# A change to a kernel

A Trainium2 kernel in raw Bass. Each change is traced through the code before it is run; then its result is given, and at the end why.

## The inputs

From the reference program:

~~~python
kernel_name = 'mk_cond_seq_d2_seqx_r4_787b85'
~~~

The reference program's inputs, by name, type and shape:

~~~text
x: float32 [2, 1024, 288]
cond_1152: float32 [2, 288]
L0_cond_W_qkv: float32 [288, 864]
L0_cond_b_qkv: float32 [864]
L0_cond_W_proj: float32 [288, 288]
L0_cond_b_proj: float32 [288]
L0_cond_W_fc1: float32 [288, 1152]
L0_cond_b_fc1: float32 [1152]
L0_cond_W_fc2: float32 [1152, 288]
L0_cond_b_fc2: float32 [288]
L0_cond_W_ada: float32 [288, 1728]
L0_cond_b_ada: float32 [1728]
L1_cond_w_adaln: float32 [288, 1728]
L1_cond_b_adaln: float32 [1728]
L1_cond_w_qkv: float32 [288, 864]
L1_cond_b_qkv: float32 [864]
L1_cond_w_proj: float32 [288, 288]
L1_cond_b_proj: float32 [288]
L1_cond_w_gate: float32 [288, 4]
L1_cond_w1: float32 [4, 288, 1152]
L1_cond_b1: float32 [4, 1152]
L1_cond_w2: float32 [4, 1152, 288]
L1_cond_b2: float32 [4, 288]
~~~

## The kernel

This version passes the check below. Parts that the changes do not touch are left out, as marked.

~~~python
from contextlib import ExitStack
import concourse.bass as bass
from concourse import mybir
ACT = mybir.ActivationFunctionType
ALU = mybir.AluOpType
AX_X = mybir.AxisListType.X
F32 = mybir.dt.float32
F32R = mybir.dt.float32r
BF16 = mybir.dt.bfloat16
ds = bass.ds
P = 128
B, SEQ, C, H = 2, 1024, 288, 16
D = C // H
FF = 4 * C
E = 4
TOKENS = B * SEQ
TILES = TOKENS // P
FULL = C // P
REST = C - FULL * P
KC = FULL + 1
NF = FF // P
BLK = 512
TPB = BLK // P
NBLK = TOKENS // BLK
HALVES = SEQ // BLK
EPS = 1e-6
SCALE = float(D) ** -0.5
HG = 4
GPB = H // HG
GROUPS = B * GPB
KT = SEQ // P
PARTS = ((0, 0), (1, 0), (0, 1))
I32 = mybir.dt.int32
U32 = mybir.dt.uint32
EBLK = 256
ETILES = EBLK // P
SLOTS_PER_E = TOKENS
TOP_K = 2
EBLOCKS = TOP_K * TOKENS // EBLK + E - 1
DEAD_BLOCKS = EBLOCKS - TOP_K * TOKENS // EBLK
SLOT_ROWS = E * SLOTS_PER_E + DEAD_BLOCKS * EBLK
CW_AT, FLAG_AT, ID_AT = C, C + E, C + E + 1
ROW = C + E + 2
CE = C + E
STACK = len(PARTS) * REST
W_LO = slice(REST, 2 * REST)
H_LO = slice(2 * REST, STACK)
HI, LO, STK = 0, FULL, 2 * FULL
SLOT = 2 * FULL + 1
PASSES = [(k + FULL * wp, k + FULL * hp, P) for k in range(FULL) for wp, hp in PARTS] + [(STK, STK, STACK)]
CX = C + STACK - REST
CHUNK = [(0, P), (P, P), (2 * P, STACK)]
# ... lines 53 to 57 left out
CHUNK_HEADS = P // D
# ... lines 59 to 68 left out
def load_chunks(eng, dst, src, sem):
    for k in range(FULL):
        eng.dma_start(dst(k)[:], src[k * P:(k + 1) * P]).then_inc(sem, 16)
    for n in range(len(PARTS)):
        eng.dma_start(dst(FULL)[n * REST:(n + 1) * REST], src[FULL * P:C]).then_inc(sem, 16)
# ... lines 74 to 86 stand in the diff
        nc.all_engine_barrier()
    def sem(name):
# ... lines 89 to 129 stand in the diff
        gate_out = sem("gate_out")
        block = ctx.enter_context(nc.Block())
        @block.sync
        def _(sp):
            for b in range(B):
# ... lines 135 to 146 stand in the diff
            nc.gpsimd.memset(T.ident[:], 0.0).then_inc(ident0, 1)
            pool.wait_ge(ident0, 1)
            nc.gpsimd.affine_select(out=T.ident[:], in_=T.ident[:], compare_op=ALU.not_equal, fill=1.0, base=0,
# ... lines 150 to 162 left out
            nc.gpsimd.tensor_copy(T.sel_parts[:], both[:]).then_inc(sel_ready, 1)
# ... lines 164 to 238 stand in the diff
class Steps:
    def __init__(self, sem):
        self.sem, self.n = sem, 0
# ... lines 242 to 245 left out
class Norm:
    def __init__(self, sb, sem):
        self.stats = sb("bn_stats", [P, TPB, 6], F32)
        self.mv = sb("mean_var", [P, TPB, 2], F32)
        self.veps = sb("var_eps", [P, TPB], F32)
        self.std = sb("std", [P, TPB], F32)
        self.rstd = sb("rstd", [P, TPB], F32)
        self.shift = sb("shift", [P, TPB], F32)
        self.xn = sb("x_normed", [P, TPB, C], F32)
        self.h = sb("h_mod", [P, KC, BLK], F32)
        self.steps = sem("norm_steps")
        self.passed = sem("waits_passed")
        self.var_ready = sem("var_ready")
        self.std_ready = sem("std_ready")
        self.shift_ready = sem("shift_ready")
        self.xn_ready = sem("xn_ready")
        self.xt_ready = sem("xt_ready")
        self.h_ready = sem("h_ready")
        self.hi_ready = sem("hi_ready")
        self.parts_ready = sem("parts_ready")
def norm_variance(nc, dve, N, X, i):
    for t in range(TPB):
        last = nc.vector.bn_stats(N.stats[:, t, :], X[:, ds(i * TPB + t, 1), 0:C].rearrange("p o c -> p (o c)"))
    last.then_inc(N.steps, 1)
    wait_alone(dve, N.steps, i * 3 + 1, N.passed)
    for t in range(TPB):
        last = nc.vector.bn_aggr(N.mv[:, t, :], N.stats[:, t, :])
    last.then_inc(N.steps, 1)
    dve.wait_ge(N.steps, i * 3 + 2)
    nc.vector.tensor_scalar(N.veps[:], N.mv[:, :, 1], EPS, None, ALU.add).then_inc(N.var_ready, 1)
def norm_scales(nc, dve, N, i):
    dve.wait_ge(N.std_ready, i + 1)
    nc.vector.reciprocal(N.rstd[:], N.std[:]).then_inc(N.steps, 1)
    dve.wait_ge(N.steps, i * 3 + 3)
    nc.vector.scalar_tensor_tensor(out=N.shift[:], in0=N.mv[:, :, 0], scalar=-1.0, in1=N.rstd[:],
                                   op0=ALU.mult, op1=ALU.mult).then_inc(N.shift_ready, 1)
def norm_apply(nc, act, N, X, i):
    act.wait_ge(N.shift_ready, i + 1)
    act.wait_ge(N.xt_ready, (i + 1) * KC)
    for t in range(TPB):
# ... lines 286 to 302 stand in the diff
    act.wait_ge(N.var_ready, i + 1)
    nc.scalar.activation(N.std[:], N.veps[:], ACT.Sqrt).then_inc(N.std_ready, 1)
def norm_modulate(nc, act, N, mod, which, psT, b, hT, i):
    def high(j):
        act.wait_ge(N.h_ready, (i + 1) * KC + j + 1)
        nc.scalar.activation(hT(*part_places(j)[0]), N.h[0:CHUNK[j][1], j, :], ACT.Copy).then_inc(N.hi_ready, 1)
    for j, (_, r) in enumerate(CHUNK):
        act.wait_ge(N.xt_ready, (i + 1) * KC + j + 1)
        act.wait_ge(N.parts_ready, i * KC + j + 1)
        nc.scalar.activation(N.h[0:r, j, :], psT[j][0:r, :], ACT.Identity, scale=mod[0:r, which + 1, j, b],
                             bias=mod[0:r, which, j, b]).then_inc(N.h_ready, 1)
# ... lines 314 to 318 left out
def norm_low(nc, dve, N, hT, i):
    for j in range(KC):
        (hi, _), (lo, rows) = part_places(j)
        dve.wait_ge(N.hi_ready, i * KC + j + 1)
        nc.vector.tensor_tensor(hT(lo, rows), N.h[rows, j, :], hT(hi, rows).bitcast(F32), ALU.subtract
# ... lines 324 to 334 stand in the diff
    with eng.Fori(0, NBLK - 1) as i:
# ... lines 336 to 340 left out
def load_group(eng, T, g, Q, K, sem):
    for i in range(2):
        for n, (q, k) in enumerate(zip(Q_TERMS, K_TERMS)):
            rows = slice(i * LANES + n * D, i * LANES + (n + 1) * D)
            heads = T.qk_scr[g].rearrange("w t (p i d) n -> w t i d p n", p=PAIRS, i=2)
            for half in range(HALVES):
                eng.dma_start(Q[rows, half, :, :].bitcast(F32), heads[0, q, i, :, :, half * BLK:(half + 1) * BLK]
# ... lines 348 to 354 stand in the diff
        bqk = sb("b_qk", [CHUNK_HEADS * D, QK_CHUNKS], F32)
        bv = sb("b_v", [P, C], F32)
        N = Norm(sb, sem)
        hT = sb("hT_parts", [P, SLOT, 2 * BLK], F32R)
        parts = [sb(f"qk_parts{c}", [CHUNK_HEADS * D, 2, BLK], F32R) for c in range(QK_CHUNKS)]
        psT = banks("xT", KC)
        psQ = banks("qk", QK_BANKS)
        psV = banks("v", 2)
        b_in = sem("b_in")
        whi_ready = sem("whi_ready")
        w_ready = sem("w_ready")
# ... lines 366 to 378 left out
        def _(sp):
            for c in range(QK_CHUNKS):
                r = chunk_rows(c)
# ... lines 382 to 387 stand in the diff
                    for c in range(QK_CHUNKS):
                        sp.wait_ge(low_ready, i * QK_CHUNKS + c + 1)
                        for r0, r, qk, hg, off in chunk_pieces(c):
                            dst = T.qk_scr[b * GPB + hg, qk, :, off:off + r, ds(half * BLK, BLK)]
# ... lines 392 to 408 left out
        def _(act):
# ... lines 410 to 417 stand in the diff
                if more:
                    norm_root(nc, act, N, i + 1)
                for c in range(QK_CHUNKS):
# ... lines 421 to 423 left out
                    nc.scalar.activation(parts[c][0:r, 0, :], psQ[c % QK_BANKS][0:r, :], ACT.Identity,
                                         bias=bqk[0:r, c:c + 1]).then_inc(high_ready, 1)
                    if more and c == 1:
                        norm_apply(nc, act, N, T.X, i + 1)
                if more:
                    norm_modulate(nc, act, N, T.mod[l], 0, psT, entry(i + 1), hT_of(i + 1), i + 1)
            over_blocks(act, body)
        @block.vector
# ... lines 432 to 442 stand in the diff
                for c in range(QK_CHUNKS):
# ... lines 444 to 452 left out
                for t in range(TPB):
# ... lines 454 to 456 left out
                    nc.vector.tensor_tensor(dst, psV[t % 2][:, 0:C].rearrange("p (g j d) -> p g j d", g=GPB, j=HG),
                                            bv[:].rearrange("p (g j d) -> p g j d", g=GPB, j=HG),
                                            ALU.add).then_inc(v_out, 1)
                    if more and t == 2:
                        norm_low(nc, dve, N, hT_of(i + 1), i + 1)
            over_blocks(dve, body)
# ... lines 463 to 469 stand in the diff
                for c in range(QK_CHUNKS):
                    r = chunk_rows(c)
                    c0 = c * CHUNK_HEADS * D
                    if c >= QK_BANKS:
                        pe.wait_ge(low_ready, i * QK_CHUNKS + c - QK_BANKS + 1)
                    for n, (ws, hs, rows) in enumerate(PASSES):
                        if c == 0 and n % len(PARTS) == 0:
                            pe.wait_ge(N.parts_ready, (i + 1) * KC + n // len(PARTS) + 1)
# ... lines 478 to 492 left out
UNITS = HG * TPB
# ... lines 494 to 497 left out
    span, n = divmod(q, UNITS)
# ... lines 499 to 507 left out
    span, rest = divmod(st + TURN_LEAD, KT)
    return span if rest == 0 and 0 < span < SPANS else None
def span_behind(st, lag):
    span, rest = divmod(st - lag, KT)
    return span - 1 if rest == 0 and span > 0 else None
def ring_counts():
# ... lines 514 to 521 left out
    for st in range(STEPS):
# ... lines 523 to 529 left out
        if (span := span_behind(st, SPREAD_LAG)) is not None:
            n += 1
            divided[span] = n
    divided[SPANS - 1] = n + 1
# ... lines 534 to 540 stand in the diff
        negm = [sb(f"neg_max{half}", [P, UNITS], F32) for half in range(HALVES)]
        mrow = sb("neg_max_rows", [UNITS, 2, P], F32R)
        OZ = [sb(f"OZ{s}", [P, BLK], F32) for s in range(HALVES)]
        sums = [sb(f"sums{s}", [P, HG * BLK // P], F32) for s in range(HALVES)]
# ... lines 545 to 547 left out
        last = sb("last_inverse", [P, BLK], F32)
# ... lines 549 to 555 left out
        psS = banks("scores", 3)
# ... lines 557 to 578 left out
        piece_split = sem("piece_split")
# ... lines 580 to 585 stand in the diff
                return psS[(HG * min(st, TAIL) + n) % 3][:]
            return psM[st % 2][:, 1, :]
        block = ctx.enter_context(nc.Block())
# ... lines 589 to 742 left out
        def _(act):
            def finish(span):
                act.wait_ge(pv_done, (span + 1) * KT)
# ... lines 746 to 751 stand in the diff
                for n, j in enumerate(head_order(st)):
                    act.wait_ge(scores_ready, HG * st + n + 1)
                    nc.scalar.activation(PR[st % 2][:, j, :], score_bank(st, n), ACT.Exp, scale=SCALE
# ... lines 755 to 759 left out
        def _(dve):
            ring = 0
            def reduce(q):
# ... lines 763 to 765 left out
                dve.wait_ge(ring_ready, ring + 1)
# ... lines 767 to 773 stand in the diff
                if span:
                    dve.wait_ge(m_loaded[(span - 1) % HALVES], 64 * ((span - 1) // HALVES + 1))
                nc.vector.tensor_copy(mrow[:, 0, :], turn).then_inc(mhi_ready, 1)
                dve.wait_ge(mhi_ready, span + 1)
                last = nc.vector.tensor_tensor(mrow[:, 1, :], turn, mrow[:, 0, :].bitcast(F32), ALU.subtract)
                last.then_inc(ring_read, 1)
                ring += 1
            def recip(span):
                g, half = divmod(span, HALVES)
                dve.wait_ge(sums_in[half], 16 * g + 16)
                nc.vector.reciprocal(full[:], sums[half][:]).then_inc(inverted, 1)
# ... lines 785 to 789 left out
            def divide(span):
# ... lines 791 to 793 left out
                nc.vector.tensor_tensor(T.O[:, g, half * BLK:(half + 1) * BLK], OZ[half][:], psM[ring % 2][:, 0, :],
                                        ALU.mult).then_inc(ring_read, 1)
                ring += 1
            def last_divide(span):
                g, half = divmod(span, HALVES)
                dve.wait_ge(ring_ready, ring + 1)
                nc.vector.reciprocal(last[:], psM[ring % 2][:, 0, :]).then_inc(last_inverse, 1)
                dve.wait_ge(last_inverse, 1)
                nc.vector.tensor_tensor(T.O[:, g, half * BLK:(half + 1) * BLK], OZ[half][:], last[:], ALU.mult
                                        ).then_inc(ring_read, 1)
# ... lines 804 to 815 stand in the diff
                    divide(span)
            last_divide(SPANS - 1)
        @block.tensor
        def _(pe):
# ... lines 820 to 844 left out
            def spread(span):
# ... lines 846 to 871 left out
            def weigh(st):
                span, k = divmod(st, KT)
                g = span // HALVES
                if k == 0 and span:
                    pe.wait_ge(oz_ready, span)
                pe.wait_ge(exp_done, HG * (st + 1))
                for j in range(HG):
                    last = nc.tensor.matmul(psO[32 * j:32 * j + 32, :], T.V[:, g, k, 32 * j:32 * j + 32],
                                            PR[st % 2][:, j, :], start=(k == 0), stop=(k == KT - 1),
                                            tile_position=(0, 32 * j))
                last.then_inc(pv_done, 1)
# ... lines 883 to 892 stand in the diff
                if units:
                    max_half(units[0], 0)
# ... lines 895 to 908 stand in the diff
                    spread(span)
            weigh(STEPS - 1)
# ... lines 911 to 914 left out
def project_stage(nc, T, l, W):
    with ExitStack() as ctx:
        sb, banks, sem = scopes(nc, ctx, f"proj{l}")
        N = Norm(sb, sem)
        psT = banks("xT", KC)
# ... lines 920 to 930 left out
        def _(sp):
            sp.dma_start(T.w1[:, 0:STK, :].bitcast(F32), T.w1_scr[E, :, 0:STK, :]).then_inc(weights_in, 16)
# ... lines 933 to 986 left out
def mlp_stage(nc, T, l, W, following):
    with ExitStack() as ctx:
        sb, banks, sem = scopes(nc, ctx, f"mlp{l}")
# ... lines 990 to 1003 left out
        blank = sb("blank_rows", [P, ETILES, ROW], F32)
# ... lines 1005 to 1014 left out
        updated = sem("updated")
        next_in = sem("next_in")
# ... lines 1017 to 1030 stand in the diff
            sp.wait_ge(next_in, 16 * CHUNK_LOADS)
        @block.gpsimd
        def _(pool):
            nc.gpsimd.memset(blank[:], 0.0).then_inc(blank_zero, 1)
# ... lines 1035 to 1038 left out
        def _(act):
            for k in range(NBLK * NF):
                act.wait_ge(h_ready, k + 1)
                if k >= RING:
# ... lines 1043 to 1048 stand in the diff
                last = nc.vector.tensor_tensor(gb2[:, b, :], T.gate[l][:, 1, b, :], b2[:], ALU.mult)
            last.then_inc(biased, 1)
            def gated(i):
                dve.wait_ge(used, (i + 1) * NF)
                if i:
                    dve.wait_ge(updated, i)
                for t in range(TPB):
                    nc.vector.tensor_tensor(upd[:, t, :], psY[(i * TPB + t) % YB][:, 0:C], T.gate[l][:, 1, i // HALVES, :],
                                            ALU.mult).then_inc(y_read, 1)
            def add(i):
# ... lines 1059 to 1061 left out
                nc.vector.tensor_tensor(x, x, upd[:], ALU.add).then_inc(updated, 1)
            for k in range(NBLK * NF):
# ... lines 1064 to 1070 left out
                                        ALU.subtract).then_inc(parts_ready, 1)
                if i and f == 1:
# ... lines 1073 to 1078 stand in the diff
                    for t in range(TPB):
# ... lines 1080 to 1085 stand in the diff
        def _(pe):
# ... lines 1087 to 1114 left out
def experts_stage(nc, T, own, scope, l, W, out):
# ... lines 1116 to 1118 left out
    with ExitStack() as ctx:
        sb, banks, sem = scopes(nc, ctx, f"experts{l}")
        NG = len(ROUTED)
        RING, LAG, XG = 3, 2, 4
        GT = max(n for _, n in ROUTED)
# ... lines 1124 to 1138 left out
        xn = sb("x_normed", [P, 2, C], F32)
        ones = sb("ones", [P, P], F32)
# ... lines 1141 to 1144 left out
        stats = rt("bn_stats", [P, GT, 6], F32)
        mv = rt("mean_var", [P, GT, 2], F32)
        veps = rt("var_eps", [P, GT], F32)
        std = rt("std", [P, GT], F32)
        rstd = rt("rstd", [P, GT], F32)
# ... lines 1150 to 1173 left out
        slots = rt("slots", [P, TILES, TOP_K], U32)
# ... lines 1175 to 1193 left out
        psT = banks("turned", 2)
        psL = banks("logits", 1)[0]
        psC = banks("counts", 1)[0]
# ... lines 1197 to 1205 left out
        var_ready = sem("var_ready")
        std_ready = sem("std_ready")
        xn_ready = sem("xn_ready")
        scaled = sem("scaled")
# ... lines 1210 to 1254 left out
            def scales(i):
                n = ROUTED[i][1]
                dve.wait_ge(std_ready, i + 1)
                nc.vector.reciprocal(rstd[:, 0:n], std[:, 0:n]).then_inc(norm_steps, 1)
                dve.wait_ge(norm_steps, 4 * i + 3)
                nc.vector.scalar_tensor_tensor(out=nshift[:, 0:n], in0=mv[:, 0:n, 0], scalar=-1.0, in1=rstd[:, 0:n],
                                               op0=ALU.mult, op1=ALU.mult).then_inc(norm_steps, 1)
# ... lines 1262 to 1338 left out
                seen["slots", i] = route(nc.vector.tensor_copy(slots[:, j0:j0 + n], slots_f[:, 0:n]))
# ... lines 1340 to 1372 left out
                seen["rows"] = route(nc.vector.scalar_tensor_tensor(out=row_of[:], in0=eb[:], scalar=float(SLOTS_PER_E),
                                                                    in1=off[:], op0=ALU.mult, op1=ALU.add))
# ... lines 1375 to 1538 left out
            def root(i):
                n = ROUTED[i][1]
                act.wait_ge(var_ready, i + 1)
                nc.scalar.activation(std[:, 0:n], veps[:, 0:n], ACT.Sqrt).then_inc(std_ready, 1)
# ... lines 1543 to 1582 left out
        def _(pe):
# ... lines 1584 to 1615 left out
            def turn_rows(b):
# ... lines 1617 to 1625 left out
                for t in range(ETILES):
                    for n in range(len(PARTS)):
                        last = nc.tensor.matmul(psT[1][n * REST:(n + 1) * REST, t * P:(t + 1) * P],
                                                x[:, t, FULL * P:C], T.ident[:], start=True, stop=True,
                                                tile_position=(0, n * REST))
# ... lines 1631 to 1676 left out
class Layer:
    def __init__(self, A, prefix, w_ada, b_ada, w_qkv, w_proj, w1, b1, w2, b2):
        self.w_ada, self.b_ada = A[prefix + w_ada], A[prefix + b_ada]
        self.w_qkv, self.b_qkv = A[prefix + w_qkv], A[prefix + "b_qkv"]
        self.w_proj, self.b_proj = A[prefix + w_proj], A[prefix + "b_proj"]
        self.w1, self.b1, self.w2, self.b2 = (A[prefix + n] for n in (w1, b1, w2, b2))
        if len(self.w1.shape) == 2:
            self.w1 = self.w1.rearrange("(o c) n -> o c n", o=1)
            self.b1 = self.b1.rearrange("(o c) -> o c", o=1)
            self.w2 = self.w2.rearrange("(o c) n -> o c n", o=1)
            self.b2 = self.b2.rearrange("(o c) -> o c", o=1)
def program(nc, A, out):
    layers = [Layer(A, "L0_cond_", "W_ada", "b_ada", "W_qkv", "W_proj", "W_fc1", "b_fc1", "W_fc2", "b_fc2"),
              Layer(A, "L1_cond_", "w_adaln", "b_adaln", "w_qkv", "w_proj", "w1", "b1", "w2", "b2")]
    layers[1].w_gate = A["L1_cond_w_gate"]
    with ExitStack() as ctx:
        sb = lambda name, shape, dt: ctx.enter_context(nc.sbuf_tensor(name, shape, dt))
        T = Shared()
        T.X = sb("X", [P, TILES, CE], F32)
        T.route = sb("router_constants", [P, 2, B, E], F32)
        T.ident = sb("ident", [P, P], F32)
        T.mod = [sb(f"mod{l}", [P, 4, KC, B], F32) for l in range(2)]
        T.gate = [sb(f"gate{l}", [P, 2, B, C], F32) for l in range(2)]
# ... lines 1700 to 1705 stand in the diff
        T.w1_scr = nc.dram_tensor("w1_parts", (E + 1, P, SLOT, FF), F32).ap()
        T.w2_scr = nc.dram_tensor("w2_parts", (E + 1, P, 2, NF, C), F32).ap()
# ... lines 1708 to 1725 stand in the diff
                    experts_stage(nc, T, own, scope, l, W, out)
                    continue
# ... lines 1728 to 1753 left out
~~~

## The check

Each version is built for the chip and then run in the instruction-level simulator with its race detector on. The run must end, and the outputs must be finite and agree with the reference within bounds. A version can fail by a data race, a semaphore race, a deadlock, NaN or inf, wrong values, a read of memory that it has not written, or a refusal by the build. The simulator fills memory that was never written with NaN and refuses most reads of bytes that still belong to an earlier tile.

## Change 1, to the kernel above

~~~diff
--- before.py
+++ after.py
@@ -74,13 +74,13 @@
 CHUNK_LOADS = FULL + len(PARTS)
 def row(ap, n):
     return ap.rearrange("(o c) -> o c", o=1).broadcast_to([n, ap.shape[0]])
-def scopes(nc, ctx, stage):
+def scopes(nc, ctx, stage, extra=()):
     def sb(name, shape, dt):
         return ctx.enter_context(nc.sbuf_tensor(f"{stage}_{name}", shape, dt))
     def banks(name, n, width=1):
         shape = [P, 512] if width == 1 else [P, width, 512]
         return [ctx.enter_context(nc.psum_tensor(f"{stage}_{name}{i}", shape, F32)) for i in range(n)]
-    sems = []
+    sems = list(extra)
     @ctx.callback
     def _():
         nc.clear_and_free_semaphores(sems)
@@ -89,41 +89,98 @@
         sems.append(nc.alloc_semaphore(name=f"{stage}_{name}"))
         return sems[-1]
     return sb, banks, sem
-def modulation(nc, T, x, cond, layers):
+CK = C // 3
+NK = C // CK
+NA = P // 32
+AW = 6 * C // NA
+MOD_PARTS = (0, 1, 3, 4)
+def ada_rows(nc, ps, sc, w, j, n):
+    r = CK + 1 if j == 0 else CK
+    return nc.tensor.matmul(ps[32 * n:32 * n + B, 0:AW], sc[0:r, j, :], w[0:r, j, n * AW:(n + 1) * AW],
+                            start=(j == 0), stop=(j == NK - 1), tile_position=(0, 32 * n))
+def ada_columns(nc, T, psT, arow, n):
+    for j, (c0, r) in enumerate(CHUNK):
+        at = slice((j * 4 + n) * B, (j * 4 + n + 1) * B)
+        a0 = MOD_PARTS[n] * C + c0
+        if j < FULL:
+            last = nc.tensor.transpose(psT[0:P, at], arow[:, a0:a0 + P], T.ident[0:B, 0:B])
+            continue
+        for m in range(len(PARTS)):
+            last = nc.tensor.matmul(psT[m * REST:(m + 1) * REST, at], arow[:, a0:a0 + REST], T.ident[0:B, 0:B],
+                                    start=True, stop=True, tile_position=(0, m * REST))
+    return last
+def ada_modulation(nc, T, l, psT):
+    for j, (_, r) in enumerate(CHUNK):
+        last = nc.vector.tensor_tensor(T.mod[l][0:r, :, j], psT[0:r, j * 4 * B:(j + 1) * 4 * B].rearrange(
+            "p (n b) -> p n b", n=4), T.plus[0:r], ALU.add)
+    return last
+def load_ada(eng, W, w, sem):
+    eng.dma_start(w[CK:CK + 1, 0, :], row(W.b_ada, 1)).then_inc(sem, 16)
+    eng.dma_start(w[0:CK], W.w_ada.rearrange("(k p) n -> p k n", p=CK)).then_inc(sem, 16)
+class FirstNorm:
+    def __init__(self, sb, sem, xn):
+        self.stats = sb("first_bn_stats", [P, TPB, 6], F32)
+        self.mv = sb("first_mean_var", [P, TPB, 2], F32)
+        self.veps = sb("first_var_eps", [P, TPB], F32)
+        self.std = sb("first_std", [P, TPB], F32)
+        self.rstd = sb("first_rstd", [P, TPB], F32)
+        self.shift = sb("first_shift", [P, TPB], F32)
+        self.xn = xn
+        self.steps = sem("first_steps")
+        self.var_ready = sem("first_var_ready")
+        self.std_ready = sem("first_std_ready")
+        self.scaled = sem("first_scaled")
+        self.xn_ready = sem("first_xn_ready")
+    def statistics(self, nc, X, tiles):
+        for t in tiles:
+            nc.vector.bn_stats(self.stats[:, t, :], X[:, t, 0:C]).then_inc(self.steps, 1)
+    def variance(self, nc, dve):
+        dve.wait_ge(self.steps, TPB)
+        for t in range(TPB):
+            last = nc.vector.bn_aggr(self.mv[:, t, :], self.stats[:, t, :])
+        last.then_inc(self.steps, 1)
+        dve.wait_ge(self.steps, TPB + 1)
+        nc.vector.tensor_scalar(self.veps[:], self.mv[:, :, 1], EPS, None, ALU.add).then_inc(self.var_ready, 1)
+    def root(self, nc, act):
+        act.wait_ge(self.var_ready, 1)
+        nc.scalar.activation(self.std[:], self.veps[:], ACT.Sqrt).then_inc(self.std_ready, 1)
+    def scales(self, nc, dve):
+        dve.wait_ge(self.std_ready, 1)
+        nc.vector.reciprocal(self.rstd[:], self.std[:]).then_inc(self.scaled, 1)
+        dve.wait_ge(self.scaled, 1)
+        nc.vector.scalar_tensor_tensor(out=self.shift[:], in0=self.mv[:, :, 0], scalar=-1.0, in1=self.rstd[:],
+                                       op0=ALU.mult, op1=ALU.mult).then_inc(self.scaled, 1)
+    def apply(self, nc, act, X):
+        act.wait_ge(self.scaled, 2)
+        for t in range(TPB):
+            nc.scalar.activation(self.xn[:, t, :], X[:, t, 0:C], ACT.Identity, scale=self.rstd[:, t:t + 1],
+                                 bias=self.shift[:, t:t + 1]).then_inc(self.xn_ready, 1)
+def modulation(nc, T, x, cond, W):
     with ExitStack() as ctx:
         sb, banks, sem = scopes(nc, ctx, "ada")
-        CK = C // 3
-        NK = C // CK
-        NA = P // 32
-        AW = 6 * C // NA
         cT = sb("cT", [CK, NK, B], F32)
-        sc = sb("sc", [CK, NK, B], F32)
         ones = sb("ones", [B, P], F32)
-        pick = sb("pick_entry", [B, B, P], F32)
         both = sb("both_rows", [P, P], F32)
-        w = [sb(f"w_ada{l}", [CK, NK, 6 * C], F32) for l in range(2)]
-        brow = [sb(f"b_ada_rows{l}", [B, 6 * C], F32) for l in range(2)]
-        arow = [sb(f"ada_rows{l}", [B, 6 * C], F32) for l in range(2)]
-        acols = [sb(f"ada_cols{l}", [B, 4, CX], F32) for l in range(2)]
-        ps = banks("ada", 2)
+        w = sb("w_ada0", [CK + 1, NK, 6 * C], F32)
+        arow = sb("ada_rows0", [B, 6 * C], F32)
+        F = FirstNorm(sb, sem, T.xn0[0])
+        ps = banks("ada", 1)[0]
         psT = banks("adaT", 1)[0]
-        GB = 2 * B
-        psG = banks("gateP", GB)
-        spread = [(l, part, b) for l in range(2) for part in ((2, 5), (2, 5, 3, 4))[l] for b in range(B)]
+        gates = [(part, b) for part in (2, 5) for b in range(B)]
+        psG = banks("gateP", len(gates))
         cond_in = sem("cond_in")
-        b_in = sem("b_in")
-        w_in = [sem(f"w_in{l}") for l in range(2)]
+        w_in = sem("w_in")
         x_in = sem("x_in")
         ident0 = sem("ident0")
         ident_ready = sem("ident_ready")
         ones_ready = sem("ones_ready")
         silu_ready = sem("silu_ready")
         pick_ready = sem("pick_ready")
+        plus_ready = sem("plus_ready")
         sel_zero = sem("sel_zero")
         sel_ready = sem("sel_ready")
         rows_ready = sem("rows_ready")
         rows_out = sem("rows_out")
-        acols_ready = sem("acols_ready")
         cols_ready = sem("cols_ready")
         cols_out = sem("cols_out")
         gate_ready = sem("gate_ready")
@@ -135,12 +192,10 @@
                 for j in range(NK):
                     sp.dma_start(cT[:, j, b:b + 1], cond[b, j * CK:(j + 1) * CK].rearrange("(p o) -> p o", o=1)
                                  ).then_inc(cond_in, 16)
-            for l in range(2):
-                sp.dma_start(brow[l][:], row(layers[l].b_ada, B)).then_inc(b_in, 16)
-            for l in range(2):
-                sp.dma_start(w[l][:], layers[l].w_ada.rearrange("(k p) n -> p k n", p=CK)).then_inc(w_in[l], 16)
-            sp.dma_start(T.X[:, :, 0:C], x.rearrange("b (t p) c -> p (b t) c", p=P)).then_inc(x_in, 16)
-            load_w_qkv(sp, T, layers[0], x_in)
+            tiles = x.rearrange("b (t p) c -> p (b t) c", p=P)
+            sp.dma_start(T.X[:, 0:TPB, 0:C], tiles[:, 0:TPB, :]).then_inc(x_in, 16)
+            load_w_qkv(sp, T, W, x_in)
+            sp.dma_start(T.X[:, TPB:TILES, 0:C], tiles[:, TPB:TILES, :]).then_inc(T.x_rest_in, 16)
             sp.wait_ge(x_in, 16 * (1 + CHUNK_LOADS))
         @block.gpsimd
         def _(pool):
@@ -164,75 +219,56 @@
             pool.wait_ge(sel_ready, 4)
         @block.scalar
         def _(act):
+            load_ada(nc.scalar, W, w, w_in)
             act.wait_ge(cond_in, 16 * B * NK)
-            nc.scalar.activation(sc[:], cT[:], ACT.Silu).then_inc(silu_ready, 1)
+            nc.scalar.activation(T.sc[0:CK], cT[:], ACT.Silu).then_inc(silu_ready, 1)
+            act.wait_ge(rows_ready, 1)
+            for n in range(NA // 2, NA):
+                nc.scalar.activation(arow[:, n * AW:(n + 1) * AW], ps[32 * n:32 * n + B, 0:AW], ACT.Copy
+                                     ).then_inc(rows_out, 1)
+            F.root(nc, act)
+            F.apply(nc, act, T.X)
+            for n, (part, b) in enumerate(gates):
+                act.wait_ge(gate_ready, n + 1)
+                nc.scalar.activation(T.gate[0][:, part // 3, b, :], psG[n][:, 0:C], ACT.Copy).then_inc(gate_out, 1)
         @block.vector
         def _(dve):
             nc.vector.memset(ones[:], 1.0).then_inc(ones_ready, 1)
+            nc.vector.memset(T.sc[CK:CK + 1, :, :], 1.0).then_inc(ones_ready, 1)
+            for n in range(4):
+                nc.vector.memset(T.plus[:, n, :], float(n % 2)).then_inc(plus_ready, 1)
             dve.wait_ge(ones_ready, 1)
             dve.wait_ge(ident_ready, 1)
             for b in range(B):
-                last = nc.vector.tensor_scalar(pick[:, b, :], ones[:], T.ident[0:B, b:b + 1], None, ALU.mult)
+                last = nc.vector.tensor_scalar(T.pick[:, b, :], ones[:], T.ident[0:B, b:b + 1], None, ALU.mult)
             last.then_inc(pick_ready, 1)
-            dve.wait_ge(b_in, 32)
-            for l in range(2):
-                dve.wait_ge(rows_ready, l + 1)
-                for n in range(NA):
-                    last = nc.vector.tensor_tensor(arow[l][:, n * AW:(n + 1) * AW], ps[l][32 * n:32 * n + B, 0:AW],
-                                                   brow[l][:, n * AW:(n + 1) * AW], ALU.add)
-                last.then_inc(rows_out, 1)
-                dve.wait_ge(rows_out, l + 1)
-                for n, part in enumerate((0, 1, 3, 4)):
-                    c0 = part * C
-                    nc.vector.tensor_scalar(acols[l][:, n, 0:FULL * P], arow[l][:, c0:c0 + FULL * P],
-                                            float(n % 2), None, ALU.add)
-                    tail = arow[l][:, c0 + FULL * P:c0 + C].rearrange("p (o c) -> p o c", o=1)
-                    last = nc.vector.tensor_scalar(acols[l][:, n, FULL * P:CX].rearrange("p (o c) -> p o c", c=REST),
-                                                   tail.broadcast_to([B, len(PARTS), REST]), float(n % 2), None, ALU.add)
-                last.then_inc(acols_ready, 1)
-                for n, (m, part, b) in enumerate(spread):
-                    if m != l:
-                        continue
-                    dve.wait_ge(gate_ready, n + 1)
-                    if part in (2, 5):
-                        nc.vector.tensor_copy(T.gate[l][:, part // 3, b, :], psG[n % GB][:, 0:C]).then_inc(gate_out, 1)
-                    else:
-                        nc.vector.tensor_scalar(T.mrow[:, part - 3, b, :], psG[n % GB][:, 0:C], float(part - 3), None,
-                                                ALU.add).then_inc(gate_out, 1)
-                dve.wait_ge(cols_ready, l + 1)
-                for j, (_, r) in enumerate(CHUNK):
-                    last = nc.vector.tensor_copy(T.mod[l][0:r, :, j], psT[0:r, j * 4 * B:(j + 1) * 4 * B].rearrange(
-                        "p (n b) -> p n b", n=4))
-                last.then_inc(cols_out, 1)
+            dve.wait_ge(x_in, 16 * (1 + CHUNK_LOADS))
+            F.statistics(nc, T.X, range(TPB))
+            F.variance(nc, dve)
+            dve.wait_ge(rows_ready, 1)
+            for n in range(NA // 2):
+                nc.vector.tensor_copy(arow[:, n * AW:(n + 1) * AW], ps[32 * n:32 * n + B, 0:AW]).then_inc(rows_out, 1)
+            F.scales(nc, dve)
+            dve.wait_ge(cols_ready, 1)
+            dve.wait_ge(plus_ready, 4)
+            ada_modulation(nc, T, 0, psT).then_inc(cols_out, 1)
         @block.tensor
         def _(pe):
             pe.wait_ge(silu_ready, 1)
-            def rows(l):
-                pe.wait_ge(w_in[l], 16)
-                for j in range(NK):
-                    for n in range(NA):
-                        last = nc.tensor.matmul(ps[l][32 * n:32 * n + B, 0:AW], sc[:, j, :], w[l][:, j, n * AW:(n + 1) * AW],
-                                                start=(j == 0), stop=(j == NK - 1), tile_position=(0, 32 * n))
-                last.then_inc(rows_ready, 1)
-            for l in range(2):
-                rows(l)
-                pe.wait_ge(pick_ready, 1)
-                pe.wait_ge(rows_out, l + 1)
-                for n, (m, part, b) in enumerate(spread):
-                    if m != l:
-                        continue
-                    if n >= GB:
-                        pe.wait_ge(gate_out, n - GB + 1)
-                    nc.tensor.matmul(psG[n % GB][:, 0:C], pick[:, b, :], arow[l][:, part * C:(part + 1) * C],
-                                     start=True, stop=True).then_inc(gate_ready, 1)
-                pe.wait_ge(acols_ready, l + 1)
-                if l:
-                    pe.wait_ge(cols_out, 1)
-                for n in range(4):
-                    for j, (c0, r) in enumerate(CHUNK):
-                        at = (j * 4 + n) * B
-                        last = nc.tensor.transpose(psT[0:r, at:at + B], acols[l][:, n, c0:c0 + r], T.ident[0:B, 0:B])
-                last.then_inc(cols_ready, 1)
+            pe.wait_ge(ones_ready, 2)
+            pe.wait_ge(w_in, 32)
+            for j in range(NK):
+                for n in range(NA):
+                    last = ada_rows(nc, ps, T.sc, w, j, n)
+            last.then_inc(rows_ready, 1)
+            pe.wait_ge(rows_out, NA)
+            for n in range(4):
+                last = ada_columns(nc, T, psT, arow, n)
+            last.then_inc(cols_ready, 1)
+            pe.wait_ge(pick_ready, 1)
+            for n, (part, b) in enumerate(gates):
+                nc.tensor.matmul(psG[n][:, 0:C], T.pick[:, b, :], arow[:, part * C:(part + 1) * C],
+                                 start=True, stop=True).then_inc(gate_ready, 1)
 def wait_alone(eng, sem, value, passed):
     eng.wait_ge(sem, value)
     eng.sem_inc(passed, 1)
@@ -286,17 +322,18 @@
         x = X[:, ds(i * TPB + t, 1), 0:C].rearrange("p o c -> p (o c)")
         last = nc.scalar.activation(N.xn[:, t, :], x, ACT.Identity, scale=N.rstd[:, t:t + 1], bias=N.shift[:, t:t + 1])
     last.then_inc(N.xn_ready, 1)
-def norm_transposes(nc, pe, N, T, psT, i):
+def norm_transposes(nc, pe, N, T, psT, i, xn=None):
+    xn = N.xn if xn is None else xn
     pe.wait_ge(N.xn_ready, i + 1)
     for j, (c0, r) in enumerate(CHUNK):
         pe.wait_ge(N.h_ready, i * KC + j + 1)
         for t in range(TPB):
             at = slice(t * P, (t + 1) * P)
             if j < FULL:
-                last = nc.tensor.transpose(psT[j][0:P, at], N.xn[:, t, c0:c0 + P], T.ident[:])
+                last = nc.tensor.transpose(psT[j][0:P, at], xn[:, t, c0:c0 + P], T.ident[:])
                 continue
             for n in range(len(PARTS)):
-                last = nc.tensor.matmul(psT[j][n * REST:(n + 1) * REST, at], N.xn[:, t, c0:C], T.ident[:],
+                last = nc.tensor.matmul(psT[j][n * REST:(n + 1) * REST, at], xn[:, t, c0:C], T.ident[:],
                                         start=True, stop=True, tile_position=(0, n * REST))
         last.then_inc(N.xt_ready, 1)
 def norm_root(nc, act, N, i):
@@ -324,11 +361,14 @@
                                 ).then_inc(N.parts_ready, 1)
 def load_w_qkv(sp, T, W, sem):
     load_chunks(sp, lambda k: T.w_qkv[:, k, :], W.w_qkv, sem)
-def split_weight(nc, eng, w, f32, whi, w_ready):
+def split_high(nc, w, f32, whi):
     for j, (_, r) in enumerate(CHUNK):
+        hi = HI + j if j < FULL else STK
+        nc.scalar.activation(w[0:r, hi, :], f32[0:r, j, :], ACT.Copy).then_inc(whi, 1)
+def split_low(nc, dve, w, f32, whi, w_ready):
+    for j in range(KC):
         hi, lo, part = (HI + j, LO + j, slice(0, P)) if j < FULL else (STK, STK, W_LO)
-        nc.vector.tensor_copy(w[0:r, hi, :], f32[0:r, j, :]).then_inc(whi, 1)
-        eng.wait_ge(whi, j + 1)
+        dve.wait_ge(whi, j + 1)
         nc.vector.tensor_tensor(w[part, lo, :], f32[part, j, :], w[part, hi, :].bitcast(F32), ALU.subtract
                                 ).then_inc(w_ready, 1)
 def over_blocks(eng, body):
@@ -348,7 +388,7 @@
                               ).then_inc(sem, 16)
             eng.dma_start(K[rows, :, :].bitcast(F32), heads[1, k, i]).then_inc(sem, 16)
 QK_BANKS = 3
-def qkv_stage(nc, T, l, W):
+def qkv_stage(nc, T, l, W, later=None):
     with ExitStack() as ctx:
         sb, banks, sem = scopes(nc, ctx, f"qkv{l}")
         w = sb("wqkv_parts", [P, SLOT, 3 * C], F32R)
@@ -382,6 +422,9 @@
                 c0 = c * CHUNK_HEADS * D
                 sp.dma_start(bqk[0:r, c:c + 1], W.b_qkv[c0:c0 + r].rearrange("(p o) -> p o", o=1)).then_inc(b_in, 16)
             sp.dma_start(bv[:], row(W.b_qkv[2 * C:3 * C], P)).then_inc(b_in, 16)
+            if later is not None:
+                sp.wait_ge(w_ready, KC)
+                load_ada(sp, later, T.w_ada, T.ada_in)
             for b in range(B):
                 with sp.Fori(0, HALVES) as half:
                     i = half + b * HALVES
@@ -410,8 +453,8 @@
             act.sem_inc(N.h_ready, KC)
             for c in range(QK_CHUNKS):
                 act.sem_inc(stored[c], 16 * pieces[c])
-            norm_root(nc, act, N, 0)
-            norm_apply(nc, act, N, T.X, 0)
+            act.sem_inc(N.std_ready, 1)
+            split_high(nc, w, T.w_qkv, whi_ready)
             norm_modulate(nc, act, N, T.mod[l], 0, psT, entry(0), hT_of(0), 0)
             act.wait_ge(b_in, 16 * (QK_CHUNKS + 1))
             def body(i, more):
@@ -432,11 +475,14 @@
         def _(dve):
             dve.sem_inc(v_out, 2)
             dve.sem_inc(N.parts_ready, KC)
-            norm_variance(nc, dve, N, T.X, 0)
-            norm_scales(nc, dve, N, 0)
-            split_weight(nc, dve, w, T.w_qkv, whi_ready, w_ready)
+            dve.sem_inc(N.steps, 3)
+            dve.sem_inc(N.var_ready, 1)
+            dve.sem_inc(N.shift_ready, 1)
+            split_low(nc, dve, w, T.w_qkv, whi_ready, w_ready)
             norm_low(nc, dve, N, hT_of(0), 0)
             dve.wait_ge(b_in, 16 * (QK_CHUNKS + 1))
+            if later is not None:
+                dve.wait_ge(T.x_rest_in, 16)
             def body(i, more):
                 if more:
                     norm_variance(nc, dve, N, T.X, i + 1)
@@ -463,7 +509,8 @@
         @block.tensor
         def _(pe):
             pe.sem_inc(N.xt_ready, KC)
-            norm_transposes(nc, pe, N, T, psT, 0)
+            pe.sem_inc(N.xn_ready, 1)
+            norm_transposes(nc, pe, N, T, psT, 0, T.xn0[l])
             pe.wait_ge(w_ready, KC)
             for i in range(NBLK):
                 at = i % 2 * BLK
@@ -534,7 +581,8 @@
     return maxima, turned, divided
 def attention_stage(nc, T, l, W, splits):
     with ExitStack() as ctx:
-        sb, banks, sem = scopes(nc, ctx, f"att{l}")
+        early = l == 0
+        sb, banks, sem = scopes(nc, ctx, f"att{l}", (T.x_rest_in, T.ada_in) if early else ())
         QS = [T.QS0] + [sb(f"QS{s}", [P, HALVES, PAIRS, BLK], F32R) for s in range(1, SLOTS)]
         KS = [T.KS0] + [sb(f"KS{s}", [P, PAIRS, SEQ], F32R) for s in range(1, SLOTS)]
         PR = [sb(f"probs{s}", [P, HG, BLK], F32) for s in range(2)]
@@ -580,6 +628,16 @@
         piece_out = [sem(f"piece_out{n}") for n in range(2)]
         gate_in = sem("router_in")
         router_steps = sem("router_steps")
+        rows_ready = sem("rows_ready")
+        rows_out = sem("rows_out")
+        cols_ready = sem("cols_ready")
+        cols_out = sem("cols_out")
+        gate_ready = sem("gate_ready")
+        gate_out = sem("gate_out")
+        arow = PR[0][0:B].rearrange("p j n -> p (j n)")
+        psA, psC, psG = psS[0], psS[1], (psS[2], psS[0])
+        spread_rows = [(part, b) for part in (2, 5, 3, 4) for b in range(B)]
+        COLUMNS_AT, MOD_AT = 9, 14
         maxima, turned, divided = ring_counts()
         def score_bank(st, n):
             if st < TAIL or n < 3:
@@ -746,6 +804,19 @@
                 if span >= HALVES:
                     act.wait_ge(ring_read, divided[span - HALVES])
                 nc.scalar.activation(OZ[span % HALVES][:], psO[:], ACT.Copy).then_inc(oz_ready, 1)
+            if early:
+                act.wait_ge(rows_ready, 1)
+                for n in range(NA):
+                    nc.scalar.activation(arow[:, n * AW:(n + 1) * AW], psA[32 * n:32 * n + B, 0:AW], ACT.Copy
+                                         ).then_inc(rows_out, 1)
+                for n, (part, b) in enumerate(spread_rows):
+                    act.wait_ge(gate_ready, n + 1)
+                    if part in (2, 5):
+                        nc.scalar.activation(T.gate[1][:, part // 3, b, :], psG[n % 2][:, 0:C], ACT.Copy
+                                             ).then_inc(gate_out, 1)
+                    else:
+                        nc.scalar.activation(T.mrow[:, part - 3, b, :], psG[n % 2][:, 0:C], ACT.Copy,
+                                             bias=float(part - 3)).then_inc(gate_out, 1)
             for st in range(STEPS):
                 if st >= 2:
                     act.wait_ge(pv_done, st - 1)
@@ -767,7 +838,7 @@
                 nc.vector.tensor_reduce(negm[half][:, c:c + 1], psM[ring % 2][:].rearrange("p a n -> p (a n)"),
                                         AX_X, ALU.max, negate=True).then_inc(ring_read, 1)
                 ring += 1
-            def rows_out(span):
+            def max_rows(span):
                 nonlocal ring
                 turn = psM[ring % 2][0:UNITS, 0, 0:P]
                 dve.wait_ge(ring_ready, ring + 1)
@@ -804,12 +875,15 @@
             for q in range(UNITS + AHEAD):
                 reduce(q)
                 if q == UNITS + 1:
-                    rows_out(0)
+                    max_rows(0)
+                if early and q == MOD_AT:
+                    dve.wait_ge(cols_ready, 1)
+                    ada_modulation(nc, T, 1, psC).then_inc(cols_out, 1)
             for st in range(STEPS):
                 for q in units_of(st):
                     reduce(q)
                 if (span := span_turned(st)) is not None:
-                    rows_out(span)
+                    max_rows(span)
                 if (span := span_behind(st, RECIP_LAG)) is not None:
                     recip(span)
                 if (span := span_behind(st, SPREAD_LAG)) is not None:
@@ -883,10 +957,36 @@
             def unit(q):
                 max_half(q, 0)
                 max_half(q, 1)
+            def ada(q):
+                if q == 1:
+                    pe.wait_ge(T.ada_in, 32)
+                if 1 <= q <= NA * NK // 2:
+                    for m in (2 * q - 2, 2 * q - 1):
+                        last = ada_rows(nc, psA, T.sc, T.w_ada, m // NA, m % NA)
+                    if q == NA * NK // 2:
+                        last.then_inc(rows_ready, 1)
+                if COLUMNS_AT <= q < COLUMNS_AT + 4:
+                    if q == COLUMNS_AT:
+                        pe.wait_ge(rows_out, NA)
+                    last = ada_columns(nc, T, psC, arow, q - COLUMNS_AT)
+                    if q == COLUMNS_AT + 3:
+                        last.then_inc(cols_ready, 1)
+                n = q - COLUMNS_AT - 4
+                if 0 <= n < len(spread_rows):
+                    part, b = spread_rows[n]
+                    if n >= 2:
+                        pe.wait_ge(gate_out, n - 1)
+                    nc.tensor.matmul(psG[n % 2][:, 0:C], T.pick[:, b, :], arow[:, part * C:(part + 1) * C],
+                                     start=True, stop=True).then_inc(gate_ready, 1)
             for q in range(UNITS + AHEAD):
                 unit(q)
+                if early:
+                    ada(q)
                 if q == UNITS + 1:
                     turn(0)
+            if early:
+                pe.wait_ge(gate_out, len(spread_rows))
+                pe.wait_ge(cols_out, 1)
             for st in range(STEPS):
                 units = list(units_of(st))
                 score(st, 0)
@@ -895,14 +995,14 @@
                 score(st, 1)
                 if units:
                     max_half(units[0], 1)
-                if st:
-                    weigh(st - 1)
                 score(st, 2)
                 if units:
                     max_half(units[1], 0)
                 score(st, 3)
                 if units:
                     max_half(units[1], 1)
+                if st:
+                    weigh(st - 1)
                 if (span := span_turned(st)) is not None:
                     turn(span)
                 if (span := span_behind(st, SPREAD_LAG)) is not None:
@@ -1017,14 +1117,15 @@
         blank_zero = sem("blank_zero")
         blank_ready = sem("blank_ready")
         blank_out = sem("blank_out")
+        F = FirstNorm(sb, sem, T.xn0[1])
         block = ctx.enter_context(nc.Block())
         @block.sync
         def _(sp):
             load_w_qkv(sp, T, following, next_in)
             sp.wait_ge(blank_ready, 1)
             for t in range(ETILES):
-                sp.dma_start(T.slots.rearrange("(k t p) r -> t p k r", t=ETILES, p=P)[t],
-                             blank[:, t:t + 1, :].broadcast_to([P, SLOT_ROWS // EBLK, ROW])).then_inc(blank_out, 16)
+                sp.dma_start(T.slots.rearrange("(k t p) r -> t p k r", t=ETILES, p=P)[t][:, :, C:ROW],
+                             blank[:, t:t + 1, C:ROW].broadcast_to([P, SLOT_ROWS // EBLK, ROW - C])).then_inc(blank_out, 16)
             sp.dma_start(T.acc[TOKENS:TOKENS + EBLK].rearrange("(t p) c -> p t c", p=P), blank[:, :, 0:C]
                          ).then_inc(blank_out, 16)
             sp.wait_ge(blank_out, 16 * (ETILES + 1))
@@ -1043,6 +1144,8 @@
                     act.wait_ge(parts_ready, k - RING + 1)
                 nc.scalar.activation(g32[k % RING][:], psH[k % RING][:], ACT.Gelu_apprx_tanh,
                                      bias=b1[:, k % NF:k % NF + 1]).then_inc(gelu_ready, 1)
+            F.root(nc, act)
+            F.apply(nc, act, T.X)
         @block.vector
         def _(dve):
             for b in range(B):
@@ -1073,6 +1176,11 @@
                     gated(i - 1)
                 if i and f == 2:
                     add(i - 1)
+                if i == 2 and f in (3, 5):
+                    dve.wait_ge(updated, 1)
+                    F.statistics(nc, T.X, range(f - 3, f - 1))
+                if i == 2 and f == 7:
+                    F.variance(nc, dve)
                 if f == NF // 2:
                     if i == 0:
                         dve.wait_ge(biased, 1)
@@ -1080,6 +1188,7 @@
                         x = T.X[:, i * TPB + t, 0:C]
                         last = nc.vector.tensor_tensor(x, x, gb2[:, i // HALVES, :], ALU.add)
                     last.then_inc(biased, 1)
+            F.scales(nc, dve)
             gated(NBLK - 1)
             add(NBLK - 1)
         @block.tensor
@@ -1700,6 +1809,11 @@
         T.mrow = sb("mlp_norm_rows1", [P, 2, B, C], F32)
         T.sel = sb("sel", [P, P], F32)
         T.sel_parts = sb("sel_parts", [P, P], F32R)
+        T.sc = sb("silu_cond", [CK + 1, NK, B], F32)
+        T.pick = sb("pick_entry", [B, B, P], F32)
+        T.plus = sb("plus_one", [P, 4, B], F32)
+        T.x_rest_in = nc.alloc_semaphore(name="x_rest_in")
+        T.ada_in = nc.alloc_semaphore(name="w_ada1_in")
         T.qk_scr = nc.dram_tensor("qk_halves", (GROUPS, 2, 2, HG * D, SEQ), F32).ap()
         T.slots = nc.dram_tensor("slot_rows", (SLOT_ROWS, ROW), F32).ap()
         T.acc = nc.dram_tensor("sums_of_experts", (TOKENS + EBLK, C), F32).ap()
@@ -1708,18 +1822,21 @@
         T.O = sb("heads_out", [P, GROUPS, SEQ], F32)
         T.O_at = nc.sbuf_base - GROUPS * SEQ * 4
         T.w_qkv = T.O[:].rearrange("p g n -> p (g n)")[:, GROUPS * SEQ - KC * 3 * C:].rearrange("p (k n) -> p k n", k=KC)
+        flat = T.O[:].rearrange("p g n -> p (g n)")
+        T.w_ada = flat[0:CK + 1, GROUPS * SEQ - NK * 6 * C:].rearrange("p (k n) -> p k n", k=NK)
+        T.xn0 = [flat[:, at:at + TPB * C].rearrange("p (t c) -> p t c", t=TPB) for at in (0, 3 * BLK + 6 * C)]
         T.wp = sb("w_proj", [P, B, GPB, CE], F32)
         T.wp_at = nc.sbuf_base - B * GPB * CE * 4
         splits = [(layers[0], E, 0, kind, k) for kind in (1, 2) for k in range(KC)]
         splits += [(layers[1], e, e, kind, k) for e in range(E) for kind in (1, 2) for k in range(KC)]
-        modulation(nc, T, A["x"], A["cond_1152"], layers)
+        modulation(nc, T, A["x"], A["cond_1152"], layers[0])
         for l, W in enumerate(layers):
             own = lambda scope, name, shape, dt: scope.enter_context(nc.sbuf_tensor(f"{name}{l}", shape, dt))
             with ExitStack() as scope:
                 T.V = own(scope, "V", [P, GROUPS, KT, HG * 32], F32)
                 T.QS0 = own(scope, "QS0_", [P, HALVES, PAIRS, BLK], F32R)
                 T.KS0 = own(scope, "KS0_", [P, PAIRS, SEQ], F32R)
-                qkv_stage(nc, T, l, W)
+                qkv_stage(nc, T, l, W, None if l else layers[1])
                 attention_stage(nc, T, l, W, splits if l == 0 else [])
             with ExitStack() as scope:
                 if l:
~~~

### Trace

1. The hunks in order.
 - `scopes` takes `extra` semaphores, which its callback clears.
 - New helpers: `ada_rows`, `ada_columns`, `ada_modulation`, `load_ada`, `FirstNorm`.
 - `modulation` handles layer 0 only. The bias becomes row 96 of `w`, and the rest of X arrives on `T.x_rest_in`.
 - `norm_transposes` takes `xn`. `split_weight` becomes `split_high` (ScalarE) and `split_low` (VectorE).
 - `qkv_stage` presets the block 0 norm semaphores, reads `T.xn0[l]` and loads `T.w_ada`.
 - `attention_stage` computes the layer 1 modulation in `psS` banks and `PR[0]`, and moves `weigh(st - 1)` after all four scores.
 - `mlp_stage` runs `FirstNorm` for the next layer and blanks only columns `C:ROW` of `T.slots`.
 - `program` adds `T.sc`, `T.pick`, `T.plus`, two semaphores and views of `T.O`.

2. Modulation, loads. `x_in` totals 16*(1+5)=96, and both sync and VectorE wait for 96, so no partial count is used. `w_in` totals 32 and is waited at 32. `T.sc[0:96]` comes from Silu and row 96 from a memset starting at partition 96. PE waits `silu_ready` 1 and `ones_ready` 2. For j=0 the contraction is 97 rows, for j=1 and j=2 it is 96, and row 96 of `w` holds the bias only at j=0, so no unwritten bias row is read.

3. Modulation, PSUM. The four n groups write partitions 32n to 32n+1, 432 columns each, one group per quadrant, so `start` in one group does not clear another's bits (the Trainium skill's PSUM page puts the zero region at bank × quadrant). VectorE copies quadrants 0 and 1 while ScalarE copies 2 and 3 of the same bank. That page calls different quadrants of one bank free of collision. The two engines write disjoint columns of `arow`.

4. Does PE read `T.ident` too early? `ada_columns` now stands before `pe.wait_ge(pick_ready, 1)`. It waits `rows_out` for 4, two of which are VectorE copies issued after `dve.wait_ge(ident_ready, 1)`. That wait closes it. `T.plus` is guarded by `plus_ready` 4. `T.pick` is guarded before the gate matmuls.

5. FirstNorm: statistics give `steps` 4, then aggregation 5. Root waits `var_ready`, scales wait `std_ready`, and apply waits `scaled` 2. ScalarE reads X after a chain from VectorE, which waited for `x_in`. In the modulation stage ScalarE reaches root after its two row copies, while VectorE needs nothing later from ScalarE. No cycle.

6. Views of `T.O`, 8192 floats. `w_qkv` is [5600,8192), `w_ada` is [3008,8192), `xn0[0]` is [0,1152), and `xn0[1]` starts at 1536+1728=3264 and ends at 4416. In qkv0 the load of `w_ada` overlaps `w_qkv`. It waits `w_ready` 3, whose three subtractions each follow the matching `whi_ready`, so both readers are done. `xn0[0]` is clear of it. What the MLP places between 0 and 5600 is left out, but 3264 equals three 512-wide slots plus 6*C, which fits `g32`, `upd` and `gb2`.

7. Preset semaphores in qkv. `steps`=3, so block 1 waits 4, 5 and 6, each met by its own instructions. PE increments `xn_ready` itself. ScalarE's next increment comes after `norm_modulate` waited for `xt_ready`, raised by PE after that preset. `x_rest_in` is waited by VectorE before block 1's statistics, and ScalarE's `norm_apply` follows through `shift_ready`. Stack chunk: ScalarE writes rows 0 to 95, then VectorE rewrites rows 32 to 63 after `whi_ready` 3.

8. Attention, the added work. PE issues row pairs at q=1..6 (12 matmuls), columns at q=9..12 and spreads at q=13..20. `arow` is [2,2048], which holds 1728. `psG[1]` is `psS[0]`, rewritten only after `rows_out` 4. At n=2, `psG[0]` waits `gate_out` 1; at n=7 the wait is 6. VectorE waits `cols_ready` at q=14, after reducing 0 to 14, so PE at q=12 is not blocked by it. PE waits `gate_out` 8 and `cols_out` 1 before the scores reuse the banks. The first Exp into `PR[0]` follows `gate_ready` 8, which covers PE's reads. The value of `AHEAD` is left out; the spreads need q up to 20. Whether the router constants read `T.mrow` in this stage is left out as well.

9. The moved `weigh`. At PE step st below `TAIL`, `score(st, 3)` needs the bank of exp(st,0). ScalarE's step st needs `pv_done` st-1, which `weigh(st - 2)` gives in PE step st-1. So it advances: st=2 needs `weigh(0)`, issued in step 1. A middle step, 64, needs `weigh(62)`, issued in step 63. `finish` also waits, and the line of its call is left out. If it follows the Exps of its step, no cycle forms. `T.O` gets its first write from `divide`, after `cols_ready`, thus after the reads of `w_ada`.

10. MLP statistics. NF=9. Block 0 gets its bias at f=4 and `add(0)` at i=1, f=2, giving `updated` 1. At i=2, f=3 and f=5, VectorE waits `updated` 1 and reads tiles 0..1 and 2..3. Variance follows at f=7. After its loop ScalarE needs no more `parts_ready`, and VectorE then waits `std_ready`. ScalarE reads X tiles 0..3 while `add(3)` concerns block 3. This ends clean.

11. The slots. Before, `blank[:, t:t + 1, :]` filled all 294 columns of each of the 8192+768=8960 rows. Now only `[:, :, C:ROW]`, six columns, is written. Who writes columns 0..287? Only the router's rows: 2*2048=4096 of them. The other 4864 rows have no printed writer there. Blocks hold 256 rows and `EBLOCKS` is 19, so the blocks processed hold 4864 rows against 4096 filled. At least 768 padded rows are therefore read, and an expert whose count is not a multiple of 256 has a block mixing real and padded rows.

12. Can a padded row stay harmless, since its flag and weights are zero? `turn_rows` contracts over the 128 rows of a tile: `nc.tensor.matmul(psT[1][...], x[:, t, FULL * P:C], T.ident[:], ...)`. Output column n is the sum over k of x[k,m]*ident[k,n]. With x[k,m] NaN in one padded row, NaN*0 is NaN, and every real token of that tile gets NaN in channels 256..287. A zero weight applied later cannot repair those tokens. The row load and any cleaning before the matmul (lines 1617 to 1625) are left out, yet no printed line supplies those bytes.

13. Weighing. The ordering work in modulation, qkv and the MLP traces clean; attention depends on `AHEAD` and on hidden lines. The strongest fault is the narrowed blanking, which is independent of the schedule: padded slot rows hold the simulator's NaN fill and an ordinary matmul spreads it over real tokens. The forecast is NaN on the way to the output, with a report of an unwritten read as the second name for the same fault.

Verdict before the run: it produces NaN or inf (chance of passing: 32 in 100).

### Result

The version produced NaN or inf.

~~~text
NonfiniteError: slot_rows has 42336 nan elements, 56.25%
~~~

## Trying a fix

Steps 11 and 12 of the trace found this fault. 42336 NaN elements at 56.25% make a read of 75264 = 256 * 294, one `EBLK` block of `slot_rows`; 42336 = 147 * 288 fits 147 padded rows lacking columns `0:C`. The blanking must supply those columns.

~~~diff
--- before.py
+++ after.py
@@ -1125,6 +1125,6 @@
             sp.wait_ge(blank_ready, 1)
             for t in range(ETILES):
-                sp.dma_start(T.slots.rearrange("(k t p) r -> t p k r", t=ETILES, p=P)[t][:, :, C:ROW],
-                             blank[:, t:t + 1, C:ROW].broadcast_to([P, SLOT_ROWS // EBLK, ROW - C])).then_inc(blank_out, 16)
+                sp.dma_start(T.slots.rearrange("(k t p) r -> t p k r", t=ETILES, p=P)[t],
+                             blank[:, t:t + 1, :].broadcast_to([P, SLOT_ROWS // EBLK, ROW])).then_inc(blank_out, 16)
             sp.dma_start(T.acc[TOKENS:TOKENS + EBLK].rearrange("(t p) c -> p t c", p=P), blank[:, :, 0:C]
                          ).then_inc(blank_out, 16)
~~~

Both blanking DMAs again write all 294 columns of all 8960 rows, so every padded row reads as zeros in columns `0:C`. Their number, the `blank_out` total of 48 and the SBUF space stay the same, and `blank` is already zeroed over its full width. The remaining risk is a fault behind the NaN, such as wrong layer 1 modulation values or a race later in the experts stage. The printed orderings trace clean, so a pass is likely. Chance of passing: 90 in 100.

The patched version passed the check.

The run confirms that filling all 294 columns removes the NaN and that the rest of the change passes with it; the patched version was not run on a chip. The patch cures the fault and gives up the narrowed fill alone. "The blanking must supply those columns" is too strong: any other write of those bytes ahead of the block load would serve as well. Clearing the padded rows after the load would leave the reported fault, since the message names `slot_rows`, the tensor that is loaded. No hunk was tested alone.

## Why change 1 failed

The rule is the check's own: DRAM that was never written holds NaN, so every byte of a padded row that a block load reads needs a writer. Before the change the fill from `blank[:, t:t + 1, :]` was that writer, for all columns of every row, wherever the routed tokens landed.

On a chip those bytes are whatever DRAM held. The printed `turn_rows` matmul contracts over the tile's rows, so a leftover NaN or inf would reach real tokens. Finite leftovers would be multiplied by the identity's zeros. Harm there depends on the leftovers; not run.

The trace in hindsight. The forecast was right about NaN from the narrowed blanking. Step 11 decided it, by asking who writes columns 0 to 287, and its counts recompute.

Step 12's spread through the `turn_rows` matmul is sound arithmetic, but the run did not show it: the message names `slot_rows` itself. Steps 11 and 12 rested on left-out router stores and row load. The element count fits padded rows without their data columns but does not prove that split alone, since 42336 is also 144 × 294; the patched version's pass supports the reading.

Step 8 (`AHEAD`) and step 9 (the place of the `finish` call) rested on left-out lines; the patched version keeps that code, so the simulator accepts it. Step 6's fit of `g32`, `upd` and `gb2` was a guess.

To carry over. When a blanking DMA of a scratch tensor is narrowed to some columns, list who writes the remaining columns of the padding rows, and check whether a later block load or a matmul contracting over rows still touches them, even if a zero weight discards those rows afterwards.
